# A change to a kernel

A Trainium2 kernel in raw Bass. Each change is traced through the code before it is run; then its result is given, and at the end why.

## The inputs

The reference program's inputs, by name, type and shape:

~~~text
x: float32 [128, 512]
src: int32 [2176]
dst: int32 [2176]
L0_gnn_W: float32 [8, 512, 64]
L0_gnn_a: float32 [8, 128, 1]
L0_ffn_r_w1: float32 [512, 128]
L0_ffn_r_b1: float32 [128]
L0_ffn_r_w2: float32 [128, 3]
L0_ffn_r_b2: float32 [3]
L0_ffn_wq0: float32 [512, 512]
L0_ffn_wk0: float32 [512, 512]
L0_ffn_wv0: float32 [512, 512]
L0_ffn_wo0: float32 [512, 512]
L0_ffn_wq1: float32 [512, 512]
L0_ffn_wk1: float32 [512, 256]
L0_ffn_wv1: float32 [512, 256]
L0_ffn_wo1: float32 [512, 512]
L0_ffn_wq2: float32 [512, 512]
L0_ffn_wk2: float32 [512, 64]
L0_ffn_wv2: float32 [512, 64]
L0_ffn_wo2: float32 [512, 512]
L1_gnn_norm1_g: float32 [512]
L1_gnn_norm1_b: float32 [512]
L1_gnn_norm2_g: float32 [512]
L1_gnn_norm2_b: float32 [512]
L1_gnn_W_conv: float32 [512, 512]
L1_gnn_b_conv: float32 [512]
L1_gnn_Wq: float32 [512, 512]
L1_gnn_Wk: float32 [512, 512]
L1_gnn_Wv: float32 [512, 512]
L1_gnn_Wo: float32 [512, 512]
L1_gnn_proj: float32 [256, 64]
L1_ffn_w_q: float32 [512, 512]
L1_ffn_keys: float32 [8, 256, 2, 32]
L1_ffn_weight_down_embed: float32 [2048, 512]
L1_ffn_weight_up_embed: float32 [2048, 512]
L2_gnn_virt_h: float32 [1, 512]
L2_gnn_virt_edge_index: int32 [2, 1]
L2_gnn_Wq: float32 [512, 512]
L2_gnn_Wk: float32 [512, 512]
L2_gnn_Wv: float32 [512, 512]
L2_gnn_bn_gamma: float32 [512]
L2_gnn_bn_beta: float32 [512]
L2_ffn_gate_Wk: float32 [512, 512]
L2_ffn_gate_bk: float32 [512]
L2_ffn_expert_queries: float32 [8, 512]
L2_ffn_Wqkv: float32 [8, 1536, 512]
L2_ffn_bqkv: float32 [8, 1536]
L2_ffn_Wo: float32 [8, 512, 512]
L2_ffn_bo: float32 [8, 512]
L2_ffn_g1: float32 [8, 512]
L2_ffn_be1: float32 [8, 512]
L2_ffn_W1: float32 [8, 64, 512]
L2_ffn_bf1: float32 [8, 64]
L2_ffn_W2: float32 [8, 512, 64]
L2_ffn_bf2: float32 [8, 512]
L2_ffn_g2: float32 [8, 512]
L2_ffn_be2: float32 [8, 512]
L3_gnn_W1: float32 [512, 512]
L3_gnn_b1: float32 [512]
L3_gnn_W2: float32 [512, 512]
L3_gnn_b2: float32 [512]
L3_gnn_W3: float32 [512, 512]
L3_gnn_b3: float32 [512]
L3_ffn_router_w: float32 [512, 8]
L3_ffn_router_b: float32 [8]
L3_ffn_Wi: float32 [8, 512, 2048]
L3_ffn_Wh: float32 [8, 512, 2048]
L3_ffn_b: float32 [8, 2048]
L3_ffn_Wo: float32 [8, 512, 512]
L3_ffn_bo: float32 [8, 512]
~~~

## The kernel

This version passes the check below. Parts that the changes do not touch are left out, as marked.

~~~python
from contextlib import ExitStack
import concourse.bass as bass
from concourse import mybir
F32 = mybir.dt.float32
BF16 = mybir.dt.bfloat16
I32 = mybir.dt.int32
U32 = mybir.dt.uint32
ALU = mybir.AluOpType
ACT = mybir.ActivationFunctionType
AX = mybir.AxisListType
P = 128
D = 512
CH = D // P
H = 8
DH = D // H
EDGES_PER_PARTITION = 2176 // P
EPS = 1e-5
SUBLAYERS = 8
PERF_N = 64
# ... lines 20 to 31 left out
DENSE_USED = {
    "l0_W": ("gqa_k_projected", 1),
    "perf_wq": ("perf_qk_projected", 1), "perf_wk": ("perf_qk_projected", 1), "perf_wv": ("perf_v_projected", 1),
    "conv": ("conv_h_projected", 1), "perf_wo": ("perf_o_projected", 2),
# ... lines 36 to 40 left out
DENSE = list(DENSE_USED)
SLOTS = 6
STEPS = {
    "gat_tensor_steps": [("gat_ht_projected", 2), ("gat_s_projected", 1), ("edges_counted", 1), ("gat_scored", 2),
# ... lines 45 to 51 left out
    "route_vector_steps": [("route_rows_ready", 1), ("route_mean_ready", 1), ("route_hidden_ready", 1), ("route_logits_ready", 1),
                           ("route_selected", 1), ("gcn_deg_ready", 1), ("adjacency_ready", 2), ("mean_sd_ready", 1),
                           ("gcn_sd_ready", 1)],
    "gqa_tensor_steps": [("gqa_q_projected", 1), ("gqa_k_projected", 1), ("gqa_scored", 2), ("gqa_v_projected", 1),
                         ("gqa_prob_transposed", 2), ("gqa_attended", 1)],
    "gqa_vector_steps": [("gqa_wq_copied", 4), ("gqa_k_ready", 1), ("gqa_max_ready", 2), ("gqa_prob_ready", 2),
# ... lines 58 to 73 stand in the diff
                          ("gate_scored", 1), ("gated_transposed", 1), ("be2_shared", 1)],
    "exph_vector_steps": [("exph_k_ready", 1), ("exph_clipped", 2), ("exph_weights_ready", 2), ("exph_h_ready", 1),
                          ("gate_max_ready", 1), ("gated_ready", 1), ("gated_t_ready", 1)],
    "exph_scalar_steps": [("exph_q_ready", 1), ("exph_exp_ready", 2), ("exph_v_ready", 1),
# ... lines 78 to 101 left out
def build(nc, A, out):
    ctx = ExitStack()
    signals = {}
    def sig(name):
        name = STEP_BASE.get(name, (name, 0))[0]
        if name not in signals:
            signals[name] = ctx.enter_context(nc.semaphore(name))
        return signals[name]
    def at(name, value):
        return sig(name), STEP_BASE.get(name, (name, 0))[1] + value
    with ctx:
        def sb(name, shape, dt=F32):
            return ctx.enter_context(nc.sbuf_tensor(name, shape, dt))
        ps = ctx.enter_context(nc.psum_tensor("ps", [P, 8, 512], F32))
        dense = sb("dense", [P, SLOTS, CH * D])
        ew = sb("ew", [P, 2, 4 * CH * D])
# ... lines 118 to 139 left out
        ident = sb("ident", [P, P])
        iota_i = sb("iota_i", [P, P], I32)
        iota_f = sb("iota_f", [P, P])
        minus_half = sb("minus_half", [P, CH])
        ones = sb("ones", [P, P])
        src_i = sb("src_i", [P, EDGES_PER_PARTITION], I32)
        dst_i = sb("dst_i", [P, EDGES_PER_PARTITION], I32)
        src_f = sb("src_f", [P, EDGES_PER_PARTITION])
        dst_f = sb("dst_f", [P, EDGES_PER_PARTITION])
        one_hot = ew[:, 1, 0:EDGES_PER_PARTITION * P].bitcast(BF16).rearrange("p (a t n) -> p a t n", a=2, n=P)
        cnt_sd = sb("cnt_sd", [P, P])
        gat_cap = sb("gat_cap", [P, P])
        mean_sd = sb("mean_sd", [P, P])
        gcn_sd = sb("gcn_sd", [P, P])
        mean_ds = sb("mean_ds", [P, P])
        gcn_ds = sb("gcn_ds", [P, P])
        mean_col = sb("mean_col", [P, 1])
# ... lines 157 to 160 left out
        y_t = sb("y_t", [P, CH, P])
        z_t = sb("z_t", [P, CH, P])
        acc = sb("acc", [P, D])
        qk_t = sb("qk_t", [P, 2 * CH, P])
        v = sb("v", [P, H * (DH + 1)])
        prob_store = sb("prob_store", [P, 4 * 4 * (DH + 1)])
        prob = prob_store[:, 0:H * P].rearrange("p (h n) -> p h n", h=H)
        prob_t = sb("prob_t", [P, H, P])
        ctxv = sb("ctxv", [P, D])
# ... lines 170 to 172 left out
        x1_t = sb("x1_t", [P, CH, P])
# ... lines 174 to 194 left out
        r_hcol = sb("r_hcol", [P, 1])
        r_p = sb("r_p", [1, 8])
        r_top = sb("r_top", [1, 8])
        selected = sb("selected", [1, 8], U32)
# ... lines 199 to 205 stand in the diff
        best = sb("best", [P, 4, TOPK])
        negbest = sb("negbest", [P, 4])
        picksum = sb("picksum", [P, H])
        pickinv = sb("pickinv", [P, H])
# ... lines 210 to 216 left out
        ew_slots = ew[:].rearrange("p u (k n) -> p (u k) n", k=4)
        gqa_wq_all = ew_slots[:, 0:3, :]
        gqa_wk_all = ew_slots[:].rearrange("p (k b) n -> p k b n", b=2)[:, 1:4, 1, :]
        gqa_wv, gqa_wo = (ew_slots[:, k, :].rearrange("p (c n) -> p c n", c=CH) for k in (4, 6))
        gqa_wq, gqa_wk = (tile.rearrange("p (m c n) -> p m c n", m=CH, c=CH) for tile in (big[:], dense[:, 0, :]))
        def l2_wqk(u):
            return ew[:, u, 0:2 * CH * D].rearrange("p (c n) -> p c n", c=CH)
        def l2_wv(u):
            return ew[:, u, 2 * CH * D:3 * CH * D].rearrange("p (c n) -> p c n", c=CH)
        def wo_of(u):
            return ew[:, u, 3 * CH * D:4 * CH * D].rearrange("p (c n) -> p c n", c=CH)
        def l3_rows(slot):
            return ew[:, slot // 4, slot % 4 * CH * D:(slot % 4 + 1) * CH * D] if slot < 8 else dense[:, slot - 8, :]
        def l3_w(n, j):
            return [l3_rows(slots[j]).rearrange("p (c n) -> p c n", c=CH) for slots in LSTM_SLOTS[n]]
        landed, so_far = {}, [0] * SLOTS
        for n, name in enumerate(DENSE):
            so_far[n % SLOTS] += 32 if name == "peer_tables" else 16
            landed[name] = so_far[n % SLOTS]
        def slot(name):
            return dense[:, DENSE.index(name) % SLOTS, :]
        def matrix(name, n=D):
# ... lines 239 to 248 stand in the diff
        peer_work, peer_work2 = (tile[:, :].rearrange("p (b n) -> p b n", b=2) for tile in (t1, h2))
        wide = big[:, :].rearrange("p (a n) -> p a n", a=2)
        kv_sb = prob_store[:, :].rearrange("p (b n) -> p b n", b=4)
        peer_all, peer_exp, peer_rest, peer_pick = (
            tile.rearrange("p (b n) -> p b n", b=4) for tile in (
                big[:, 0:4 * PICKS], big[:, 4 * PICKS:8 * PICKS], prob_t[:].rearrange("p h n -> p (h n)"),
                prob_store[:, 0:4 * PICKS]))
        h_t = (ctx_t, x1_t)
# ... lines 257 to 262 left out
        gathered_t = {2: z_t[:], 3: qk_t[:, 0:CH, :], 4: z_t[:]}
        routed_h = {2: x1, 3: h2, 4: x1}
        routed_out = {2: ctxv[:], 3: qk_t[:, CH:2 * CH, :].rearrange("p c n -> p (c n)"), 4: ctxv[:]}
        order = sb("order", [P, E], U32)
        def bank(b):
            return ps[:, b, :]
        def bank_heads(b):
            return ps[:, b, :].rearrange("p (h d) -> p h d", h=H)
        def ctx_half(copy, a):
            r = slice(DH * a, DH * a + DH)
            pt = ps[r, a, 0:CH * PERF_N].rearrange("p (c n) -> p c n", c=CH)
            copy(x1_t[r, :, 0:PERF_N], pt)
            return copy(x1_t[r, :, PERF_N:P], pt[:, :, PERF_N - 1:PERF_N].broadcast_to([DH, CH, P - PERF_N]))
# ... lines 276 to 279 left out
        def _(sp):
            def load_dense(name):
                n = DENSE.index(name)
                if n >= SLOTS:
                    done, value = DENSE_USED[DENSE[n - SLOTS]]
                    sp.wait_ge(*at(done, value))
                s = sig(f"dense_landed{n % SLOTS}")
                if name == "peer_tables":
                    sp.dma_start(peer_down, A["peer_down"][:, :, 0:PICKS]).then_inc(s, 16)
                    sp.dma_start(peer_up, A["peer_up"][0:PICKS, :].rearrange("(c p) n -> p c n", p=P)).then_inc(s, 16)
                elif name == "l0_W":
                    sp.dma_start(slot(name)[:, 0:CH * D // 2], A[name][:, 0:CH * D // 2]) \
                        .then_inc(sig("gat_w_first_landed"), 16)
                    sp.dma_start(slot(name)[:, CH * D // 2:], A[name][:, CH * D // 2:]).then_inc(s, 16)
                else:
                    sp.dma_start(slot(name), A[name].rearrange("p c n -> p (c n)")).then_inc(s, 16)
            def load_l2(e, u):
                sp.dma_start(l2_wqk(u), A["l2_wqk"][e]).then_inc(sig(f"l2_wqk_landed{u}"), 16)
                sp.dma_start(l2_wv(u), A["l2_wv"][e]).then_inc(sig(f"l2_wv_landed{u}"), 16)
                sp.dma_start(wo_of(u), A["l2_wo"][e]).then_inc(sig(f"l2_wo_landed{u}"), 16)
                sp.dma_start(ew1[:, u], A["l2_w1"][e]).then_inc(sig(f"l2_small_landed{u}"), 16)
                sp.dma_start(ew2[:, u], A["l2_w2"][e]).then_inc(sig(f"l2_small_landed{u}"), 16)
            def load_l2_rows(e, u):
                sp.dma_start(erows[:, u], A["l2_rows"][e].rearrange("(a r) n -> a r n", a=1)
                             .broadcast_to([P, 5, D])).then_inc(sig(f"l2_rows_landed{u}"), 16)
            def load_lstm(e, j, slot):
                sp.dma_start(l3_rows(slot), A["l3_w"][e][j]).then_inc(sig(f"l3_landed{slot}"), 16)
            def load_biases(e, u, rows):
                sp.dma_start(erows[rows, u, 0:3, :], A["l3_brow"][e].rearrange("(a r) n -> a r n", a=1)
                             .broadcast_to([rows.stop - rows.start, 3, D])).then_inc(sig(f"l3_biases_landed{u}"), 16)
# ... lines 310 to 340 stand in the diff
            load_l2(0, 0)
            load_dense(DENSE[SLOTS + 1])
            load_l2(1, 1)
            for name in DENSE[SLOTS + 2:]:
                load_dense(name)
            def reload_wqk(n):
                sp.wait_ge(*at("l2_qk_projected", n * 2 - 2))
                sp.dma_start(l2_wqk(n % 2), A["l2_wqk"][n]).then_inc(sig(f"l2_wqk_landed{n % 2}"), 16)
            def reload_wv(n):
                sp.wait_ge(*at("l2_v_projected", n - 1))
                sp.dma_start(l2_wv(n % 2), A["l2_wv"][n]).then_inc(sig(f"l2_wv_landed{n % 2}"), 16)
# ... lines 352 to 354 left out
            for n in range(2, E):
                u = n % 2
                sp.wait_ge(*at("l2_o_projected", n * 2 - 2))
                sp.dma_start(wo_of(u), A["l2_wo"][n]).then_inc(sig(f"l2_wo_landed{u}"), 16)
# ... lines 359 to 361 left out
                sp.dma_start(ew1[:, u], A["l2_w1"][n]).then_inc(sig(f"l2_small_landed{u}"), 16)
                sp.dma_start(ew2[:, u], A["l2_w2"][n]).then_inc(sig(f"l2_small_landed{u}"), 16)
# ... lines 364 to 378 left out
            low, high, whole = slice(0, DH), slice(DH, P), slice(0, P)
            def expert_of_rank(r):
                return sp.value_load(order[0:1, r:r + 1], min_val=0, max_val=E - 1)
# ... lines 382 to 441 left out
        def _(pool):
            pool.memset(ident[:], 0.0).then_inc(sig("pool_cleared"), 1)
            pool.memset(gat_r[:], 0.0).then_inc(sig("pool_cleared"), 1)
            pool.memset(minus_half[:], -0.5).then_inc(sig("const_ready"), 1)
            pool.memset(ones[:], 1.0).then_inc(sig("const_ready"), 1)
            pool.iota(iota_i[:], pattern=[[1, P]], base=0, channel_multiplier=0).then_inc(sig("iota_ready"), 1)
            pool.wait_ge(*at("pool_cleared", 2))
            pool.affine_select(out=ident[:], in_=ident[:], compare_op=ALU.not_equal, fill=1.0, base=0,
# ... lines 450 to 462 left out
                pool.wait_ge(*at("bn_var_ready", k + 1))
                pool.tensor_tensor(bn_rstd[:], bn_mv[:, :, 1], minus_half[:], ALU.pow).then_inc(sig("bn_rstd_ready"), 1)
            layer_norm_rstd(0)
# ... lines 466 to 473 stand in the diff
            layer_norm_rstd(3)
            def pair_sums(k):
                for h in (2 * k, 2 * k + 1):
# ... lines 477 to 484 left out
            def diagonal(k):
# ... lines 486 to 488 left out
                pool.tensor_scalar(x1_t[:, 0, :], ident[:], pickinv[:, 2 * k:2 * k + 1], None, ALU.mult) \
# ... lines 490 to 524 left out
            pool.affine_select(out=upper, in_=ones[:], compare_op=ALU.is_gt, fill=0.0, base=0,
# ... lines 526 to 530 left out
        def _(act):
            for tile, name in ((src_i[:], "src"), (dst_i[:], "dst")):
                act.dma_start(tile, A[name]).then_inc(sig("edges_landed"), 16)
            act.preload_act_table(ACT.Exp)
            def layer_norm_t(k):
                for half in range(2):
                    act.wait_ge(*at("y_transposed", 2 * k + half + 1))
                    last = nc.scalar.copy(y_t[:, 2 * half:2 * half + 2, :].rearrange("p c n -> p (c n)"),
                                          ps[:, 7 - half, 0:2 * P])
                last.then_inc(sig("y_t_ready"), 1)
            def exps(scores_max, done, n, scale, halves=range(2)):
                for a in halves:
                    act.wait_ge(*at(scores_max, n * 2 + (a + 1)))
                    for g in range(4):
                        s = 4 * a + g
                        last = nc.scalar.activation(prob[:, s, :], ps[:, 3 + a, g * P:(g + 1) * P], ACT.Exp,
# ... lines 547 to 549 left out
            for half in range(2):
                act.wait_ge(*at("gat_ht_projected", half + 1))
                nc.scalar.copy(qk_t[:, 2 * half:2 * half + 2, :].rearrange("p c n -> p (c n)"), ps[:, half, 0:2 * P]) \
                    .then_inc(sig("gat_ht_ready"), 1)
            for h in range(H):
                if h % 4 == 0:
                    act.wait_ge(*at("gat_max_ready", h // 4 + 1))
                nc.scalar.activation(prob[:, h, :], prob[:, h, :], ACT.Exp, bias=nmax[:, h:h + 1],
                                     accum_out=rsum[:, h:h + 1]).then_inc(sig("gat_prob_ready"), 1)
            act.wait_ge(*at("gat_prob_transposed", 2))
            nc.scalar.copy(prob_t[:, 4:8, :].rearrange("p h n -> p (h n)"), bank(6)).then_inc(sig("gat_prob_t_ready1"), 1)
            act.wait_ge(*at("gat_out_ready", 1))
            nc.scalar.activation(t1[:], ctxv[:], ACT.Exp, bias=small[:, 0:1], accum_out=small[:, 1:2]) \
# ... lines 563 to 567 left out
            act.wait_ge(*at("gqa_wk_landed", 48))
            act.wait_ge(*at("route_selected", 1))
            variant = act.value_load(selected[0:1, 0:1], min_val=0, max_val=2)
            for m in range(CH):
                nc.scalar.copy(gqa_wk[:, m].rearrange("p c n -> p (c n)"),
                               gqa_wk_all[:, bass.ds(variant, 1), m * CH * P:(m + 1) * CH * P]
                               .rearrange("p k n -> p (k n)")).then_inc(sig("gqa_wk_copied"), 1)
            act.wait_ge(*at("gqa_q_projected", 1))
            nc.scalar.copy(qk_t[:, 0:CH, :].rearrange("p c n -> p (c n)"), bank(0)).then_inc(sig("gqa_q_ready"), 1)
            exps("gqa_max_ready", "gqa_exps_ready", 0, DH ** -0.5)
            act.wait_ge(*at("gqa_prob_transposed", 2))
            nc.scalar.copy(prob_t[:, 4:8, :].rearrange("p h n -> p (h n)"), bank(7)).then_inc(sig("gqa_prob_t_ready1"), 1)
# ... lines 580 to 591 stand in the diff
                r = slice(DH * a, DH * a + DH)
                last = nc.scalar.copy(pair_v[r, :, a, 0:DH],
                                      ps[r, 1, :].rearrange("p (g a d) -> p g a d", g=4, a=2)[:, :, a, :])
            last.then_inc(sig("perf_v_ready"), 1)
            for w in (1, 0):
# ... lines 597 to 601 left out
                last.then_inc(sig("perf_exp_ready"), 1)
            act.wait_ge(*at("conv_h_projected", 1))
            nc.scalar.copy(ctxv[:], bank(3)).then_inc(sig("conv_h_ready"), 1)
            act.wait_ge(*at("perf_kv_done", 1))
            for k in (1, 3):
                nc.scalar.copy(kv_sb[:, k, :], ps[:, KV_BANKS[k], 0:4 * (DH + 1)]).then_inc(sig("perf_kv_ready_act"), 1)
            act.wait_ge(*at("perf_q_transposed", 1))
            nc.scalar.copy(prob_t[:, 4:8, :].rearrange("p h n -> p (h n)"), bank(5)).then_inc(sig("perf_q_t_ready1"), 1)
# ... lines 610 to 615 left out
            ctx_half(nc.scalar.copy, 1).then_inc(sig("perf_ctx_t_ready1"), 1)
            layer_norm_t(3)
            act.wait_ge(*at("peer_q_projected", 2))
            nc.scalar.mul(qk_t[:, 2:4, :].rearrange("p c n -> p (c n)"), ps[:, 5, 0:2 * P], (1.0 + EPS) ** -0.5) \
# ... lines 620 to 622 left out
            nc.scalar.activation(x1_t[:, 2:4, :].rearrange("p c n -> p (c n)"), ps[:, 5, 0:2 * P],
                                 ACT.Gelu_apprx_tanh).then_inc(sig("peer_gelu_ready"), 1)
            act.preload_act_table(ACT.Exp)
            def diagonal(k):
# ... lines 627 to 629 left out
                nc.scalar.mul(x1_t[:, 1, :], ident[:], pickinv[:, 2 * k + 1:2 * k + 2]).then_inc(sig("peer_diag_ready1"), 1)
            for k in range(H // 2):
# ... lines 632 to 635 left out
                if k == 2:
                    act.wait_ge(*at("gate_folded", 1))
                    nc.scalar.copy(ctxv[0:E, :], ps[0:E, 0, :]).then_inc(sig("gate_fold_ready"), 1)
# ... lines 639 to 647 left out
            nc.scalar.copy(qk_t[:, 0:CH, :].rearrange("p c n -> p (c n)"), bank(0)).then_inc(sig("exph_q_ready"), 1)
# ... lines 649 to 653 left out
            nc.scalar.copy(heads_v[:, :, 0:DH], bank_heads(2)).then_inc(sig("exph_v_ready"), 1)
# ... lines 655 to 661 left out
            def prob_t_copy(n):
                act.wait_ge(*at("l2_prob_transposed", n * 2 + 2))
                nc.scalar.copy(prob_t[:, 4:8, :].rearrange("p h n -> p (h n)"), bank(6)).then_inc(sig("l2_prob_t_ready1"), 1)
            def expert_act(n, b, has_next, has_second):
                act.wait_ge(*at("l2_attended", n + 1))
                nc.scalar.copy(ctx_t[:].rearrange("p c n -> p (c n)"), bank(b)).then_inc(sig("l2_ctx_t_ready"), 1)
# ... lines 668 to 673 left out
                nc.scalar.copy(x1_t[:].rearrange("p c n -> p (c n)"), bank(7)).then_inc(sig("l2_x1_t_ready"), 1)
# ... lines 675 to 680 left out
                nc.scalar.activation(h2[:], bank(7), ACT.Gelu).then_inc(sig("l2_h2_ready"), 1)
# ... lines 682 to 697 left out
            for k in range(3):
                act.wait_ge(*at("gcn_h_projected", 2 * k + 1))
                nc.scalar.copy(ctxv[:, 0:D // 2], ps[:, 0, 0:D // 2]).then_inc(sig("gcn_h_ready0"), 1)
# ... lines 701 to 727 left out
            def gathered_copy(n):
                act.wait_ge(*at("l3_gathered", routed_before(n) + 1))
                nc.scalar.copy(gathered_t[n].rearrange("p c n -> p (c n)"), bank(5)).then_inc(sig("l3_gathered_t_ready"), 1)
            def routed_h_copy(n):
                act.wait_ge(*at("l3_h_transposed", routed_before(n) + 1))
                nc.scalar.copy(h_t[n % 2][:].rearrange("p c n -> p (c n)"), bank(6)).then_inc(sig("l3_h_t_ready"), 1)
# ... lines 734 to 766 left out
        def _(pe):
            def weights(name):
                pe.wait_ge(*at(f"dense_landed{DENSE.index(name) % SLOTS}", landed[name]))
# ... lines 770 to 779 left out
            def project_term(b, in_t, w, c):
                return pe.matmul(bank(b), in_t[:, c, :], w[:, c, :], start=(c == 0), stop=(c == CH - 1))
            def project(b, in_t, w):
                for c in range(CH):
                    last = project_term(b, in_t, w, c)
                return last
            def project_t(b, in_t, w, chunks=CH, first=0, n=P):
                for m in range(chunks):
                    for c in range(CH):
                        last = pe.matmul(ps[:, b, m * n:(m + 1) * n], w[:, c, (first + m) * P:(first + m + 1) * P],
                                         in_t[:, c, 0:n], start=(c == 0), stop=(c == CH - 1))
                return last
# ... lines 792 to 813 left out
            def residual_first(banks, updated):
                pe.wait_ge(*at("x_updated", updated))
                for half, b in enumerate(banks):
                    pe.matmul(ps[:, b, 0:D // 2], ident[:], x[:, half * D // 2:(half + 1) * D // 2], start=True, stop=False)
            def residual_project(banks, in_t, w, chunks):
                for half, b in enumerate(banks):
# ... lines 820 to 823 left out
            def residual_quarters(banks, updated):
                pe.wait_ge(*at("x_updated", updated))
                for c, b in enumerate(banks):
                    pe.matmul(ps[:, b, 0:P], ident[:], x[:, c * P:(c + 1) * P], start=True, stop=False)
            def residual_transposed(banks, first):
                for c, b in enumerate(banks):
                    pe.wait_ge(*at("bn_out_ready", first + c + 1))
                    pe.matmul(ps[:, b, 0:P], z_t[:, c, :], ident[:], start=False, stop=True) \
                        .then_inc(sig("residual_summed"), 1)
            def transpose_rows(b, rows):
                for c in range(CH):
                    last = pe.transpose(ps[:, b, c * P:(c + 1) * P], rows[:, c * P:(c + 1) * P], ident[:])
                return last
# ... lines 837 to 842 left out
            for m in range(CH):
                if m == 2:
                    weights("l0_W")
                for c in range(CH):
                    last = pe.matmul(ps[:, m // 2, m % 2 * P:(m % 2 + 1) * P], gat_w[:, m, c, :], y_t[:, c, :],
# ... lines 848 to 851 left out
            for c in range(CH):
                if c % 2 == 0:
                    pe.wait_ge(*at("gat_ht_ready", c // 2 + 1))
                last = pe.matmul(ps[0:F2, 2, 0:P], attn_a[:, c, :], qk_t[:, c, :], start=(c == 0), stop=(c == CH - 1))
            last.then_inc(sig("gat_s_projected"), 1)
            pe.wait_ge(*at("one_hot_ready", 2))
            for t in range(EDGES_PER_PARTITION):
                last = pe.matmul(ps[:, 5, 0:P], one_hot[:, 0, t, :], one_hot[:, 1, t, :],
                                 start=(t == 0), stop=(t == EDGES_PER_PARTITION - 1))
            last.then_inc(sig("edges_counted"), 1)
            for a in range(2):
                pe.wait_ge(*at("gat_lr_ready", 2 + a))
                pe.matmul(ps[:, 3 + a, :], gat_l[:], gat_r[:, 4 * a:4 * a + 4, :], start=True, stop=True) \
                    .then_inc(sig("gat_scored"), 1)
            for c in range(CH):
                last = pe.matmul(bank(0).rearrange("p (m n) -> p m n", m=CH), y_t[:, c, :], gat_w[:, :, c, :],
# ... lines 868 to 871 left out
            for h in range(H):
                if h >= 4:
                    pe.wait_ge(*at("gat_prob_ready", h + 1))
                last = pe.transpose(ps[:, 5 + h // 4, h % 4 * P:(h % 4 + 1) * P], prob[:, h, :], ident[:])
# ... lines 876 to 901 left out
            pe.transpose(ps[:, 5, 0:P], cnt_sd[:], ident[:]).then_inc(sig("counts_transposed"), 1)
            keep_clock(1, times=9)
            pe.wait_ge(*at("y_t_ready", 2))
            def project_copied(b, w, copied):
                for m in range(CH):
                    pe.wait_ge(*at(copied, m + 1))
                    for c in range(CH):
                        last = pe.matmul(ps[:, b, m * P:(m + 1) * P], w[:, m, c, :], y_t[:, c, :],
                                         start=(c == 0), stop=(c == CH - 1))
                return last
            project_copied(0, gqa_wq, "gqa_wq_copied").then_inc(sig("gqa_q_projected"), 1)
            pe.wait_ge(*at("adjacency_ready", 2))
            pe.transpose(ps[:, 6, 0:P], mean_ds[:], ident[:])
            pe.transpose(ps[:, 6, P:2 * P], gcn_ds[:], ident[:]).then_inc(sig("adjacency_transposed"), 1)
            project_copied(1, gqa_wk, "gqa_wk_copied").then_inc(sig("gqa_k_projected"), 1)
            pe.wait_ge(*at("gqa_wv_landed", 16))
            project_term(2, y_t, gqa_wv, 0)
# ... lines 919 to 921 left out
            for c in range(1, CH):
                last = project_term(2, y_t, gqa_wv, c)
# ... lines 924 to 929 left out
            attend(4, "gqa_prob_t_ready0", "gqa_prob_t_ready1", 0).then_inc(sig("gqa_attended"), 1)
            residual_first((2, 3), 1)
            pe.wait_ge(*at("gqa_ctx_t_ready", 1))
            pe.wait_ge(*at("gqa_wo_landed", 16))
            residual_project((2, 3), ctx_t, gqa_wo, CH)
            keep_clock(7, times=7)
            layer_norm_transpose(2)
# ... lines 937 to 983 stand in the diff
            for m in range(2):
                for g in range(4):
                    last = pe.matmul(ps[:, KV_BANKS[2 * m + g // 2], g % 2 * pair:(g % 2 + 1) * pair],
# ... lines 987 to 990 left out
            for g in range(4):
                for m in range(2):
                    s = 2 * g + m
                    last = pe.transpose(ps[:, 4 + s // 4, s % 4 * P:(s % 4 + 1) * P],
                                        wide[:, 0, g * PERF_M + m * P:g * PERF_M + (m + 1) * P], ident[:])
            last.then_inc(sig("perf_q_transposed"), 1)
            pe.wait_ge(*at("conv_h_ready", 1))
            pe.wait_ge(*at("mean_sd_ready", 1))
            for c in range(CH):
                last = pe.matmul(ps[:, 3, c * P:(c + 1) * P], ctxv[:, c * P:(c + 1) * P], mean_sd[:],
# ... lines 1001 to 1003 left out
            pe.wait_ge(*at("perf_kv_ready_act", 2))
# ... lines 1005 to 1014 left out
            for a in range(2):
                r = slice(DH * a, DH * a + DH)
                for g in range(4):
                    last = pe.matmul(ps[r, a, g * PERF_N:(g + 1) * PERF_N], ctxv[r, g * DH:(g + 1) * DH], ident[r, r],
# ... lines 1019 to 1023 left out
            weights("perf_wo")
            for half in range(2):
                project_t(3 + 2 * half, x1_t, matrix("perf_wo"), chunks=2, first=2 * half) \
# ... lines 1027 to 1035 left out
            project_t(0, y_t, matrix("peer_wq"), chunks=2).then_inc(sig("peer_q_projected"), 1)
            project_t(5, y_t, matrix("peer_wq"), chunks=2, first=2).then_inc(sig("peer_q_projected"), 1)
            pe.wait_ge(*at("peer_q_ready", 1))
            pe.wait_ge(*at("late_params_landed", 160))
            for r in range(4):
                rows = slice(32 * r, 32 * r + 32)
# ... lines 1042 to 1086 left out
            project_t(0, y_t, matrix("exph_wq")).then_inc(sig("exph_q_projected"), 1)
            weights("exph_wk")
            project_t(1, y_t, matrix("exph_wk")).then_inc(sig("exph_k_projected"), 1)
# ... lines 1090 to 1111 left out
            transpose_rows(0, ctxv).then_inc(sig("exph_h_transposed"), 1)
# ... lines 1113 to 1171 left out
            def expert_h2(n, u):
                pe.wait_ge(*at("l2_h1_ready", n + 1))
                pe.matmul(bank(7), h1_t[:], ew2[:, u, :], start=True, stop=True).then_inc(sig("l2_h2_projected"), 1)
# ... lines 1175 to 1208 left out
            pe.transpose(ps[0:E, 7, 0:P], gated[:], ident[:]).then_inc(sig("gated_transposed"), 1)
            expert_v(0, (2, 3))
            pe.wait_ge(*at("gated_t_ready", 1))
            pe.matmul(bank(7), gated_t[:], be2[:], start=True, stop=True).then_inc(sig("be2_shared"), 1)
# ... lines 1213 to 1349 left out
            pe.transpose(ps[0:E, 5, 0:P], gated[:], ident[:]).then_inc(sig("lstm_gated_transposed"), 1)
            lstm_gates(0, (2,))
            pe.wait_ge(*at("lstm_gated_t_ready", 1))
            pe.matmul(bank(7), gated_t[:], lstm_bo[:], start=True, stop=True).then_inc(sig("lstm_bo_shared"), 1)
# ... lines 1354 to 1380 left out
        def _(dve):
# ... lines 1382 to 1392 left out
            def layer_norm_routed(k):
# ... lines 1394 to 1398 left out
                dve.tensor_scalar(t1[:], x[:], ln_mv[:, 0:1], None, ALU.subtract).then_inc(sig("route_rows_ready"), 1)
# ... lines 1400 to 1426 left out
            def batch_norm(k, in_t, gamma, beta):
# ... lines 1428 to 1438 left out
                dve.tensor_tensor(bn_shift[:], cols[:, beta, :], bn_shift[:], ALU.subtract)
                settle()
                for c in range(CH):
                    dve.tensor_scalar(z_t[:, c, :], in_t[:, c, :], bn_scale[:, c:c + 1], bn_shift[:, c:c + 1],
                                      ALU.mult, ALU.add).then_inc(sig("bn_out_ready"), 1)
            def maxima(scored, done, n, scale):
                for a in range(2):
                    s = slice(4 * a, 4 * a + 4)
                    dve.wait_ge(*at(scored, n * 2 + (a + 1)))
                    dve.tensor_reduce(nmax[:, s], bank_chunks(3 + a), AX.X, ALU.max, negate=True)
                    settle()
                    dve.tensor_scalar(nmax_s[:, s], nmax[:, s], scale, None, ALU.mult).then_inc(sig(done), 1)
            def normalise(exps_done, done, n, halves=range(2)):
                for a in halves:
                    s = slice(4 * a, 4 * a + 4)
# ... lines 1454 to 1456 left out
                    dve.tensor_tensor(prob[:, s, :], prob[:, s, :], rinv[:, s].unsqueeze(2).broadcast_to([P, 4, P]),
# ... lines 1458 to 1469 left out
            layer_norm(0)
            dve.wait_ge(*at("edges_landed", 32))
            dve.wait_ge(*at("iota_ready", 1))
            dve.tensor_copy(src_f[:], src_i[:])
            dve.tensor_copy(dst_f[:], dst_i[:])
            dve.tensor_copy(iota_f[:], iota_i[:])
            settle()
            for k, ends in enumerate((src_f, dst_f)):
                dve.tensor_tensor(one_hot[:, k, :, :],
                                  iota_f[:].unsqueeze(1).broadcast_to([P, EDGES_PER_PARTITION, P]),
                                  ends[:].unsqueeze(2).broadcast_to([P, EDGES_PER_PARTITION, P]),
                                  ALU.is_equal).then_inc(sig("one_hot_ready"), 1)
            dve.wait_ge(*at("gat_s_projected", 1))
            dve.tensor_copy(gat_l[0:H], ps[0:H, 2, 0:P]).then_inc(sig("gat_lr_ready"), 1)
            dve.wait_ge(*at("gat_r_ready", 2))
            for a in range(2):
# ... lines 1486 to 1488 left out
            dve.wait_ge(*at("edges_counted", 1))
            dve.wait_ge(*at("const_ready", 3))
            dve.tensor_copy(cnt_sd[:], ps[:, 5, 0:P]).then_inc(sig("counts_ready"), 1)
            dve.tensor_tensor(gat_cap[:], ps[:, 5, 0:P], ident[:], ALU.add)
# ... lines 1493 to 1497 left out
            for a in range(2):
                s = slice(4 * a, 4 * a + 4)
                dve.wait_ge(*at("gat_scored", a + 1))
                dve.tensor_tensor(prob[:, s, :], bank_chunks(3 + a), gat_cap[:].unsqueeze(1).broadcast_to([P, 4, P]),
                                  ALU.min)
                settle()
                dve.scalar_tensor_tensor(prob[:, s, :], prob[:, s, :], 0.2, prob[:, s, :], ALU.mult, ALU.max)
                settle()
                dve.tensor_reduce(nmax[:, s], prob[:, s, :], AX.X, ALU.max, negate=True).then_inc(sig("gat_max_ready"), 1)
            dve.wait_ge(*at("gat_h_projected", 1))
            dve.tensor_copy(v[:, 0:D], bank(0)).then_inc(sig("gat_h_ready"), 1)
            dve.wait_ge(*at("gat_prob_transposed", 1))
            dve.tensor_copy(prob_t[:, 0:4, :].rearrange("p h n -> p (h n)"), bank(5)).then_inc(sig("gat_prob_t_ready0"), 1)
# ... lines 1511 to 1514 left out
            dve.tensor_tensor(ctxv[:].rearrange("p (h d) -> p h d", h=H), bank_heads(0),
                              rinv[:].unsqueeze(2).broadcast_to([P, H, DH]), ALU.mult)
            settle()
            dve.tensor_reduce(small[:, 0:1], ctxv[:], AX.X, ALU.max, negate=True).then_inc(sig("gat_out_ready"), 1)
# ... lines 1519 to 1532 left out
            dve.tensor_reduce(small[0:1, 0:1], r_p[0:1, 0:3], AX.X, ALU.max, negate=True) \
# ... lines 1534 to 1541 left out
            dve.max_index(selected[:], r_top[:], r_p[0:1, :]).then_inc(sig("route_selected"), 1)
            dve.wait_ge(*at("gqa_wq_landed", 48))
            dve.wait_ge(*at("route_selected", 1))
            variant = dve.value_load(selected[0:1, 0:1], min_val=0, max_val=2)
            for m in range(CH):
                dve.tensor_copy(gqa_wq[:, m].rearrange("p c n -> p (c n)"),
                                gqa_wq_all[:, bass.ds(variant, 1), m * CH * P:(m + 1) * CH * P]
                                .rearrange("p k n -> p (k n)")).then_inc(sig("gqa_wq_copied"), 1)
            dve.wait_ge(*at("counts_transposed", 1))
            dve.tensor_reduce(deg_col[:], ps[:, 5, 0:P], AX.X, ALU.add)
            dve.tensor_tensor(gcn_ds[:], ps[:, 5, 0:P], ident[:], ALU.add)
# ... lines 1553 to 1565 left out
            dve.tensor_copy(qk_t[:, CH:, :].rearrange("p c n -> p (c n)"), bank(1)).then_inc(sig("gqa_k_ready"), 1)
# ... lines 1567 to 1569 left out
            dve.tensor_copy(v[:, 0:D], bank(2)).then_inc(sig("gqa_v_ready"), 1)
            dve.wait_ge(*at("gqa_prob_transposed", 1))
            dve.tensor_copy(prob_t[:, 0:4, :].rearrange("p h n -> p (h n)"), bank(5)).then_inc(sig("gqa_prob_t_ready0"), 1)
            dve.wait_ge(*at("gqa_attended", 1))
            dve.memset(v[:], 0.0)
            settle()
            for a in range(2):
# ... lines 1577 to 1598 stand in the diff
            dve.wait_ge(*at("perf_k_products", 1))
            row_maxima(small[:, 4:8], 1)
            dve.wait_ge(*at("perf_kmax_transposed", 1))
            dve.tensor_reduce(perf_k2[:], ps[0:4, 2, P:2 * P].rearrange("g (a n) -> g a n", a=2), AX.X, ALU.max)
            settle()
            dve.tensor_copy(perf_r[:], perf_k2[:].unsqueeze(2).broadcast_to([4, 2, PERF_N])) \
                .then_inc(sig("perf_kmax_rows_ready"), 1)
# ... lines 1606 to 1612 stand in the diff
            settle()
            dve.scalar_tensor_tensor(small[:, 16:20], ps[:, 0, 0:4], -0.5, small[:, 8:12], ALU.mult, ALU.subtract) \
                .then_inc(sig("perf_bias_ready0"), 1)
            for w in (1, 0):
                dve.wait_ge(*at("perf_exp_ready", 2 - w))
# ... lines 1618 to 1623 left out
            dve.tensor_copy(prob_t[:, 0:4, :].rearrange("p h n -> p (h n)"), bank(4)).then_inc(sig("perf_q_t_ready0"), 1)
            dve.wait_ge(*at("conv_t_ready", 1))
            dve.tensor_tensor(ctx_t[:], ctx_t[:], y_t[:], ALU.add)
            dve.wait_ge(*at("perf_attended", 1))
            halves = [slice(DH * a, DH * a + DH) for a in range(2)]
            num = [ps[r, 4:8:3, 0:4 * (DH + 1)].rearrange("p b (g a e) -> p b g a e", g=2, a=2)[:, :, :, a, :]
                   for a, r in enumerate(halves)]
            for a, r in enumerate(halves):
# ... lines 1632 to 1636 left out
            for a, r in enumerate(halves):
                last = dve.tensor_tensor(
                    ctxv[r, 0:4 * DH].rearrange("p (b g d) -> p b g d", b=2, g=2), num[a][:, :, :, 0:DH],
# ... lines 1640 to 1651 left out
            dve.tensor_scalar(qk_t[:, 0:2, :].rearrange("p c n -> p (c n)"), ps[:, 0, 0:2 * P], (1.0 + EPS) ** -0.5, None,
# ... lines 1653 to 1715 left out
            dve.tensor_copy(qk_t[:, CH:, :].rearrange("p c n -> p (c n)"), bank(1)).then_inc(sig("exph_k_ready"), 1)
# ... lines 1717 to 1755 left out
            def v_bias(n, u, it):
                dve.wait_ge(*at(f"l2_rows_landed{u}", it * 16 + 16))
                dve.wait_ge(*at("l2_v_projected", n + 1))
                dve.tensor_tensor(v[:, 0:D], bank(2), erows[:, u, BV, :], ALU.add).then_inc(sig("l2_v_ready"), 1)
# ... lines 1760 to 1767 left out
            def prob_t_copy(n):
                dve.wait_ge(*at("l2_prob_transposed", n * 2 + 1))
                dve.tensor_copy(prob_t[:, 0:4, :].rearrange("p h n -> p (h n)"), bank(5)).then_inc(sig("l2_prob_t_ready0"), 1)
# ... lines 1771 to 1840 left out
            dve.tensor_tensor(acc[:], x[:], bank(7), ALU.add).then_inc(sig("l2_h2_ready"), 1)
# ... lines 1842 to 1850 left out
            for k in range(3):
                dve.wait_ge(*at("gcn_h_projected", 2 * k + 2))
                dve.tensor_copy(ctxv[:, D // 2:], ps[:, 2, 0:D // 2]).then_inc(sig("gcn_h_ready1"), 1)
# ... lines 1854 to 1913 left out
            def lstm_hidden(n):
                rows = routed_h[n][:] if n in routed_h else h_t[n % 2][:].rearrange("p c n -> p (c n)")
# ... lines 1916 to 1932 left out
            def routed_out_copy(n):
# ... lines 1934 to 1936 left out
                dve.tensor_copy(routed_out[n], bank(3 + n % 2)).then_inc(sig("l3_expert_added"), 1)
# ... lines 1938 to 1950 left out
            dve.tensor_tensor(acc[:], x[:], bank(7), ALU.add).then_inc(sig("lstm_bo_added"), 1)
# ... lines 1952 to 2061 left out
~~~

## The check

Each version is built for the chip and then run in the instruction-level simulator with its race detector on. The run must end, and the outputs must be finite and agree with the reference within bounds. A version can fail by a data race, a semaphore race, a deadlock, NaN or inf, wrong values, a read of memory that it has not written, or a refusal by the build. The simulator fills memory that was never written with NaN and refuses most reads of bytes that still belong to an earlier tile.

## Change 1, to the kernel above

~~~diff
--- before.py
+++ after.py
@@ -58,16 +58,15 @@
                          ("gqa_v_ready", 1), ("gqa_prob_t_ready0", 1)],
     "gqa_scalar_steps": [("gqa_wk_copied", 4), ("gqa_q_ready", 1), ("gqa_exps_ready", 2), ("gqa_prob_t_ready1", 1),
                          ("gqa_ctx_t_ready", 1)],
-    "gps_tensor_steps": [("perf_qk_projected", 1), ("perf_qk_transposed", 1), ("perf_v_projected", 1), ("perf_k_products", 1),
-                         ("perf_q_products", 1), ("perf_diag_summed", 1), ("perf_kmax_transposed", 1),
-                         ("perf_kmax_spread", 1), ("conv_h_projected", 1),
+    "gps_tensor_steps": [("perf_qk_projected", 1), ("perf_v_projected", 1), ("perf_k_products", 1), ("perf_diag_summed", 1),
+                         ("perf_kmax_transposed", 1), ("perf_q_products", 1), ("perf_kmax_spread", 1), ("conv_h_projected", 1),
                          ("perf_kv_done", 1), ("perf_q_transposed", 1), ("conv_mixed", 1), ("perf_attended", 1),
                          ("perf_ctx_transposed", 1), ("perf_o_projected", 2)],
-    "gps_vector_steps": [("perf_rows_ready", 1), ("perf_sq_ready", 1), ("perf_t_ready", 2),
+    "gps_vector_steps": [("perf_rows_ready", 1), ("perf_t_scaled", 2), ("perf_t_ready", 1), ("perf_sq_ready", 1),
                          ("perf_kmax_ready", 1), ("perf_kmax_rows_ready", 1), ("perf_bias_ready1", 1),
                          ("perf_qmax_ready", 1), ("perf_bias_ready0", 1), ("perf_features_ready", 2),
                          ("perf_kv_ready", 2), ("perf_q_t_ready0", 1), ("perf_ctx_ready", 1), ("perf_ctx_t_ready0", 1)],
-    "gps_scalar_steps": [("perf_qk_ready", 1), ("perf_t_ready_act", 2), ("perf_v_ready", 1), ("perf_exp_ready", 2), ("conv_h_ready", 1), ("perf_kv_ready_act", 2),
+    "gps_scalar_steps": [("perf_v_ready", 1), ("perf_exp_ready", 2), ("conv_h_ready", 1), ("perf_kv_ready_act", 2),
                          ("perf_q_t_ready1", 1), ("conv_t_ready", 1), ("perf_ctx_t_ready1", 1)],
     "exph_tensor_steps": [("exph_q_projected", 1), ("exph_k_projected", 1), ("exph_scored", 2), ("exph_v_projected", 1),
                           ("exph_attended", 1), ("exph_h_transposed", 1),
@@ -199,7 +198,6 @@
         small = sb("small", [P, 32])
         perf_r = sb("perf_r", [4, 2, PERF_N])
         perf_k2 = sb("perf_k2", [4, 2])
-        perf_sums = sb("perf_sums", [P, H])
         topv = sb("topv", [P, 4, TOPK])
         topi = sb("topi", [P, 4, TOPK], U32)
         topif = sb("topif", [P, 4, TOPK])
@@ -239,10 +237,6 @@
             return slot(name)[:, 0:CH * n].rearrange("p (c n) -> p c n", c=CH)
         peer_down = slot("peer_tables")[:, 0:CH * PICKS].rearrange("p (c n) -> p c n", c=CH)
         peer_up = slot("peer_tables")[:, CH * PICKS:CH * PICKS + 2 * D].rearrange("p (c n) -> p c n", c=2)
-        def perf_block(w, a):
-            r = slice(DH * a, DH * a + DH)
-            return (qk_t[r, CH * w:CH * w + CH, PERF_N * a:PERF_N * (a + 1)],
-                    ps[r, 3, :].rearrange("p (g w n) -> p g w n", g=CH, w=2)[:, :, w, :])
         heads_v = v[:, :].rearrange("p (h e) -> p h e", h=H)
         pair_v = v[:, :].rearrange("p (g a e) -> p g a e", g=4, a=2)
         hd = ctxv[:, :].rearrange("p (g a d) -> p g a d", g=4, a=2)
@@ -310,31 +304,31 @@
             sp.dma_start(x[:], A["x"]).then_inc(sig("x_landed"), 16)
             load_dense("l0_W")
             sp.dma_start(attn_a, A["gat_a"]).then_inc(sig("gat_a_landed"), 16)
-            for name in DENSE[1:SLOTS]:
-                load_dense(name)
+            for n in range(3):
+                sp.dma_start(gqa_wq_all[:, n, :], A["gqa_wq"][n]).then_inc(sig("gqa_wq_landed"), 16)
             for tile, name in ((r_w1[:], "r_w1"), (r_w2[:], "r_w2"), (r_b1[:], "r_b1")):
                 sp.dma_start(tile, A[name]).then_inc(sig("router_landed"), 16)
             sp.dma_start(r_b2[:], A["r_b2"]).then_inc(sig("router_landed"), 16)
             for n in range(3):
-                sp.dma_start(gqa_wq_all[:, n, :], A["gqa_wq"][n]).then_inc(sig("gqa_wq_landed"), 16)
+                sp.dma_start(gqa_wk_all[:, n, :], A["gqa_wk"][n]).then_inc(sig("gqa_wk_landed"), 16)
+            for name in DENSE[1:SLOTS]:
+                load_dense(name)
             sp.dma_start(cols[:], A["cols"]).then_inc(sig("params_landed"), 16)
             sp.dma_start(proj_t[0:DH], A["proj_t"]).then_inc(sig("params_landed"), 16)
             sp.dma_start(proj_t[DH:P], A["proj_t"]).then_inc(sig("params_landed"), 16)
+            sp.wait_ge(*at("edges_counted", 1))
+            sp.wait_ge(*at("route_selected", 1))
+            variant = sp.value_load(selected[0:1, 0:1], min_val=0, max_val=2)
+            for tile, name in ((gqa_wv, "wv"), (gqa_wo, "wo")):
+                sp.dma_start(tile.rearrange("p c n -> p (c n)"), A[f"gqa_{name}"][variant]) \
+                    .then_inc(sig(f"gqa_{name}_landed"), 16)
             for tile, name in ((keys_t[:], "keys_t"), (bqk[:], "bqk"), (bf1[:], "bf1"), (eq_t[:], "eq_t"),
                                (be2[:], "be2"), (router_w[:], "router_w"), (lstm_b[:], "lstm_b"),
                                (lstm_bo[:], "lstm_bo")):
                 sp.dma_start(tile, A[name][0] if name == "keys_t" else A[name]).then_inc(sig("late_params_landed"), 16)
             sp.dma_start(gcn_b3[:], A["gcn_b3"].broadcast_to([P, D])).then_inc(sig("late_params_landed"), 16)
             sp.dma_start(router_b[:], A["router_b"].broadcast_to([P, E])).then_inc(sig("late_params_landed"), 16)
-            sp.wait_ge(*at("edges_counted", 1))
-            for n in range(3):
-                sp.dma_start(gqa_wk_all[:, n, :], A["gqa_wk"][n]).then_inc(sig("gqa_wk_landed"), 16)
             load_l2_rows(0, 0)
-            sp.wait_ge(*at("route_selected", 1))
-            variant = sp.value_load(selected[0:1, 0:1], min_val=0, max_val=2)
-            for tile, name in ((gqa_wv, "wv"), (gqa_wo, "wo")):
-                sp.dma_start(tile.rearrange("p c n -> p (c n)"), A[f"gqa_{name}"][variant]) \
-                    .then_inc(sig(f"gqa_{name}_landed"), 16)
             load_l2_rows(1, 1)
             load_dense(DENSE[SLOTS])
             sp.wait_ge(*at("residual_summed", 2))
@@ -466,8 +460,6 @@
             layer_norm_rstd(1)
             pool.wait_ge(*at("gcn_deg_ready", 1))
             pool.tensor_tensor(dis_col[:], deg_col[:], minus_half[:, 0:1], ALU.pow).then_inc(sig("gcn_dis_ready"), 1)
-            pool.wait_ge(*at("gqa_attended", 1))
-            pool.memset(qk_t[:], 0.0).then_inc(sig("perf_blocks_cleared"), 1)
             layer_norm_rstd(2)
             batch_norm_rstd(0)
             batch_norm_rstd(1)
@@ -580,12 +572,6 @@
             act.wait_ge(*at("gqa_attended", 1))
             nc.scalar.copy(ctx_t[:].rearrange("p c n -> p (c n)"), bank(4)).then_inc(sig("gqa_ctx_t_ready"), 1)
             layer_norm_t(2)
-            act.wait_ge(*at("perf_qk_projected", 1))
-            nc.scalar.mul(ctxv[:], bank(0), DH ** -0.25).then_inc(sig("perf_qk_ready"), 1)
-            act.wait_ge(*at("perf_blocks_cleared", 1))
-            act.wait_ge(*at("perf_qk_transposed", 1))
-            for w in (1, 0):
-                nc.scalar.copy(*perf_block(w, 0)).then_inc(sig("perf_t_ready_act"), 1)
             act.wait_ge(*at("perf_v_projected", 1))
             act.wait_ge(*at("v_cleared", 1))
             for a in range(2):
@@ -937,47 +923,33 @@
             pe.wait_ge(*at("y_t_ready", 3))
             pe.wait_ge(*at("x_updated", 2))
             weights("perf_wq")
+            project_t(0, y_t, matrix("perf_wq"))
             weights("perf_wk")
-            for c in range(CH):
-                for w, name in enumerate(("perf_wq", "perf_wk")):
-                    last = pe.matmul(ps[DH * w:DH * w + DH, 0, :], y_t[:, c, 0:PERF_N], matrix(name)[:, c, :],
-                                     start=(c == 0), stop=(c == CH - 1))
-            last.then_inc(sig("perf_qk_projected"), 1)
+            project_t(3, y_t, matrix("perf_wk")).then_inc(sig("perf_qk_projected"), 1)
             pe.wait_ge(*at("perf_rows_ready", 1))
             weights("perf_wv")
-            project_term(1, x1_t, matrix("perf_wv"), 0)
-            project_term(1, x1_t, matrix("perf_wv"), 1)
-            pe.wait_ge(*at("perf_qk_ready", 1))
-            transpose_rows(3, ctxv).then_inc(sig("perf_qk_transposed"), 1)
-            project_term(1, x1_t, matrix("perf_wv"), 2)
-            project_term(1, x1_t, matrix("perf_wv"), 3).then_inc(sig("perf_v_projected"), 1)
+            project(1, x1_t, matrix("perf_wv")).then_inc(sig("perf_v_projected"), 1)
+            pe.wait_ge(*at("perf_t_ready", 1))
             pe.wait_ge(*at("params_landed", 48))
             def performer_products(w):
-                pe.wait_ge(*at("perf_t_ready", 2 - w))
-                pe.wait_ge(*at("perf_t_ready_act", 2 - w))
                 for g in range(4):
                     last = pe.matmul(ps[:, 4 + 2 * w + g // 2, (g % 2) * PERF_M:(g % 2 + 1) * PERF_M],
                                      qk_t[:, 4 * w + g, :], proj_t[:], start=True, stop=True)
                 last.then_inc(sig("perf_k_products" if w else "perf_q_products"), 1)
             performer_products(1)
-            performer_products(0)
-            for w in range(2):
-                rows = slice(DH * w, DH * w + DH)
-                for a in range(2):
-                    last = pe.matmul(ps[DH * a:DH * a + DH, 2 * w, 0:4], ident[rows, rows],
-                                     perf_sums[rows, :].rearrange("p (g a) -> p a g", a=2)[:, a, :], start=True, stop=True)
+            pe.wait_ge(*at("perf_sq_ready", 1))
+            for s in range(8):
+                last = pe.matmul(ps[:, 0, s:s + 1], prob[:, s, :], ones[:, 0:1], start=True, stop=True)
             last.then_inc(sig("perf_diag_summed"), 1)
-            pe.wait_ge(*at("bn_out_ready", CH))
-            weights("conv")
-            project_term(3, z_t, matrix("conv"), 0)
             pe.wait_ge(*at("perf_kmax_ready", 1))
             pe.transpose(ps[0:4, 2, P:2 * P], small[:, 4:8], ident[:]).then_inc(sig("perf_kmax_transposed"), 1)
-            project_term(3, z_t, matrix("conv"), 1)
+            performer_products(0)
             pe.wait_ge(*at("perf_kmax_rows_ready", 1))
             pe.matmul(ps[:, 2, 2 * P:2 * P + 4], perf_r[:].rearrange("g a n -> g (a n)"), ident[0:4, 0:4],
                       start=True, stop=True).then_inc(sig("perf_kmax_spread"), 1)
-            project_term(3, z_t, matrix("conv"), 2)
-            project_term(3, z_t, matrix("conv"), 3).then_inc(sig("conv_h_projected"), 1)
+            pe.wait_ge(*at("bn_out_ready", CH))
+            weights("conv")
+            project(3, z_t, matrix("conv")).then_inc(sig("conv_h_projected"), 1)
             pe.wait_ge(*at("perf_features_ready", 1))
             pe.wait_ge(*at("perf_v_ready", 1))
             pair = 2 * (DH + 1)
@@ -1577,22 +1549,24 @@
                 last = dve.memset(pair_v[DH * a:DH * a + DH, :, a, DH:DH + 1], 1.0)
             last.then_inc(sig("v_cleared"), 1)
             residual_norm(2, 0, residual_halves((2, 3)), residual_halves((2, 3)))
+            dve.memset(qk_t[:], 0.0)
             dve.wait_ge(*at("y_t_ready", 3))
             dve.tensor_copy(x1_t[:].rearrange("p c (a n) -> p c a n", a=2),
                             y_t[:, :, 0:PERF_N].unsqueeze(2).broadcast_to([P, CH, 2, PERF_N])).then_inc(sig("perf_rows_ready"), 1)
             dve.wait_ge(*at("params_landed", 48))
             node_statistics(y_t)
             batch_norm(0, y_t, N1G, N1B)
-            dve.wait_ge(*at("perf_qk_ready", 1))
-            squares = prob_store[:, 0:D]
-            dve.tensor_tensor(squares, ctxv[:], ctxv[:], ALU.mult)
-            settle()
-            dve.tensor_reduce(perf_sums[:], squares.rearrange("p (h d) -> p h d", h=H), AX.X, ALU.add) \
-                .then_inc(sig("perf_sq_ready"), 1)
-            dve.wait_ge(*at("perf_blocks_cleared", 1))
-            dve.wait_ge(*at("perf_qk_transposed", 1))
-            for w in (1, 0):
-                dve.tensor_copy(*perf_block(w, 1)).then_inc(sig("perf_t_ready"), 1)
+            dve.wait_ge(*at("perf_qk_projected", 1))
+            for a in range(2):
+                r = slice(DH * a, DH * a + DH)
+                for w in range(2):
+                    last = dve.tensor_scalar(qk_t[r, CH * w:CH * w + CH, PERF_N * a:PERF_N * (a + 1)],
+                                             ps[r, 3 * w, :].rearrange("p (s n) -> p s n", s=CH)[:, :, 0:PERF_N],
+                                             DH ** -0.25, None, ALU.mult)
+                last.then_inc(sig("perf_t_scaled"), 1)
+            settle()
+            dve.memset(small[:, 3:4], 0.0).then_inc(sig("perf_t_ready"), 1)
+            dve.tensor_tensor(prob[:], qk_t[:], qk_t[:], ALU.mult).then_inc(sig("perf_sq_ready"), 1)
             def row_maxima(out, w):
                 dve.tensor_reduce(out, ps[:, 4 + 2 * w:6 + 2 * w, :].rearrange("p b (g m) -> p (b g) m", m=PERF_M),
                                   AX.X, ALU.max).then_inc(sig("perf_kmax_ready" if w else "perf_qmax_ready"), 1)
@@ -1606,7 +1580,7 @@
             dve.wait_ge(*at("perf_kmax_spread", 1))
             dve.tensor_copy(small[:, 12:16], ps[:, 2, 2 * P:2 * P + 4])
             settle()
-            dve.scalar_tensor_tensor(small[:, 20:24], ps[:, 2, 0:4], -0.5, small[:, 12:16], ALU.mult, ALU.subtract) \
+            dve.scalar_tensor_tensor(small[:, 20:24], ps[:, 0, 4:8], -0.5, small[:, 12:16], ALU.mult, ALU.subtract) \
                 .then_inc(sig("perf_bias_ready1"), 1)
             dve.wait_ge(*at("perf_q_products", 1))
             row_maxima(small[:, 8:12], 0)
~~~

### Trace

1. The diff, in order.
   - Step tables: `perf_qk_transposed`, `perf_qk_ready` and `perf_t_ready_act` go; `perf_t_scaled` (2) is new; `perf_t_ready` falls to 1; the tensor and vector lists are reordered.
   - `perf_sums` and `perf_block` are removed.
   - SP queue: the three `gqa_wq` loads move up; the three `gqa_wk` loads move up, above `sp.wait_ge(*at("edges_counted", 1))`; the wv/wo loads move ahead of the late parameters; `load_l2_rows(0, 0)` moves down. Touches `ew`, `gqa_wq_landed`, `gqa_wk_landed`.
   - Pool: the `qk_t` memset and its `gqa_attended` wait go.
   - ACT: the scaled copy of bank 0, two block copies and their waits go.
   - PE: q and k are projected transposed into banks 0 and 3; products, diagonal sums and conv are reordered; diagonal sums go to bank 0 columns 0-7.
   - DVE: memset of `qk_t`, four scaled copies, `prob` squares, and a bias read from bank 0 columns 4-7.

2. Step tables against the code. PE increments after the change: `perf_qk_projected`, `perf_v_projected`, `perf_k_products`, `perf_diag_summed`, `perf_kmax_transposed`, `perf_q_products`, `perf_kmax_spread`, `conv_h_projected`. That is the new list order. DVE: rows 1, scaled 1+1 (one per `a`), t_ready 1, sq_ready 1, then kmax. The order and counts agree. `DENSE_USED` still names `perf_qk_projected` and `conv_h_projected`, both still incremented.

3. SP: `gqa_wq` early. `gqa_wq_all = ew_slots[:, 0:3, :]` is slots 0 to 2 of `ew`, unit 0, elements 0 to 6143. Does an early reader or writer share them? `one_hot` is in unit 1, so this load does not meet it. The DVE reader waits `gqa_wq_landed` 48 = 3 x 16. Closed for the printed users.

4. SP: `gqa_wk` early. Which bytes? `ew` is `[P, 2, 4 * CH * D]`, with CH * D = 2048, so unit u has 8192 fp32 and `ew_slots` has 8 slots of 2048. `rearrange("p (k b) n -> p k b n", b=2)[:, 1:4, 1, :]` takes slot 2k + 1 for k = 1, 2, 3: slots 3, 5, 7. Slot 5 is unit 1, elements 2048 to 4095.

   The edge one-hots: `one_hot = ew[:, 1, 0:EDGES_PER_PARTITION * P].bitcast(BF16)`. EDGES_PER_PARTITION is 2176 // 128 = 17, so the range is unit 1, elements 0 to 2175. That is all of slot 4 and 2176 - 2048 = 128 fp32 elements of slot 5.

   In bf16 terms the view has 2 x 17 x 128 = 4352 elements. The shared part is 4096 to 4351; less 2176 for a = 1 this is 1920 to 2175, which is t = 15 and t = 16 of the destination one-hots. So the n = 1 load of `gqa_wk` (slot 5) writes the same 512 bytes per partition as those two.

5. Is anything ordering them? Before the change the three loads stood after `sp.wait_ge(*at("edges_counted", 1))`, and PE increments that on the last matmul that reads `one_hot` (t = 16). After it, the SP sequence is `x`, `load_dense("l0_W")`, `gat_a`, three wq, four router tensors, three wk, then the dense loads and parameters, and only then the wait. `load_dense` waits only when `n >= SLOTS`; `l0_W` is not shown with its index, but it is loaded before `DENSE[1:SLOTS]`, so it is index 0 and has no wait. No wait therefore precedes the wk loads on SP in this stretch.

   The other side: DVE writes `one_hot[:, k, :, :]` for k = 0, 1 after `layer_norm(0)`, `edges_landed` 32 and `iota_ready` 1. Nothing printed there names `gqa_wk_landed`. PE reads after `one_hot_ready` 2 only. `gqa_wk_landed` 48 is awaited by ACT just before its `gqa_wk` copies, much later.

   Could `layer_norm(0)` order it, through `x_landed`? That load is issued earlier than wk, and the Trainium skill's DMA page says that completion is not in issue order; even if it were, x landing says nothing of a later DMA. So the DMA write to slot 5 and the DVE write (k = 1) of the same bytes are unordered, and so are the DMA write and the PE reads at t = 15, 16.

   Either landing does damage as well. If wk lands last but before the PE reads, the counts take weight bits; if DVE writes last, ACT may later copy slot 5 with 0/1 patterns in place of weights in variant 1. The absent ordering itself is the fault, on every schedule.

6. wv and wo: slots 4 and 6. Slot 4 is under `one_hot`, but these two stay after `edges_counted` and `route_selected`. Sound.

7. Pool's removed memset. It waited `gqa_attended`. The new `dve.memset(qk_t[:], 0.0)` follows `residual_norm(2, ...)` on DVE, which consumes banks (2, 3) that PE fills after its gqa score matmuls; the residual helper's body is left out, but DVE itself waits `gqa_attended` 1 earlier in program order, which carries the same ordering.

8. PE into banks 0 and 3. `project_t(0, ...)` and `project_t(3, ...)` come after `y_t_ready` 3 and `x_updated` 2. Bank 3 was read by DVE's residual norm; `x_updated` 2 follows that norm's last read of it. Each writes four 128-column groups, 512 fp32, one bank. Every column group is started and stopped before the next starts, so cleared bits harm none.

9. DVE scaled copies: `ps[r, 3 * w, :]` gives banks 0 and 3; view `[64, 4, 64]` into `qk_t[r, 4w:4w+4, 64a:64a+64]`, same shape and same start partition. One PSUM tensor input each. The memset is separated from them by the statistics and `batch_norm`, whose printed part contains `settle()`; its body is left out.

10. `perf_t_ready` sits on the memset of `small[:, 3:4]` after `settle()`. PE then reads `qk_t` for products. `prob` squares read `qk_t` only, which nothing writes there; `prob` is 8 x 128 = 1024 of 1040 columns in `prob_store`. PE waits `perf_sq_ready` before reading.

11. Diagonal sums overwrite bank 0 columns 0 to 7, after `perf_sq_ready`, past the DVE reads of bank 0. Bias 1 reads columns 4 to 7 (keys, w = 1) and bias 0 columns 0 to 3. Both follow `perf_kmax_spread`, later on PE than the sums, and matmuls complete in program order by the skill's TensorE page. Conv into bank 3 comes after the scaled copies, through `perf_t_ready`.

12. Weighing. The performer rewrite is consistent on the printed lines. The moved `gqa_wk` loads are not: slot 5 overlaps the last 128 words of `one_hot`, and the wait that kept them apart now comes after the load. It is met early, in the first sublayer, and does not depend on timing. Any value damage would follow from the same overlap and be met later. The forecast is that the race detector reports the DMA into `ew` against the one-hot accesses.

Verdict before the run: it fails with a data race (chance of passing: 4 in 100).

### Result

The version failed with a data race.

~~~text
RaceCondition: Single-core race (core 0)
WRITE(ew) without proper synchronization with prior op WRITE(ew) that updates gqa_wk_landed to 32, but this WRITE only waited on gqa_wk_landed >= 0. The prior op is SDMA packets on HWDGE queue of SP (qSPDynamicHW) engines 0,1,2,3,4,5,6,7,8,9,10,11,12,13,14,15 (#12 on engine 0).
Prior Instruction I-64 :  SP DMACopy out=[dt.float32@ew_set+10240:[[16384, 128], [1, 2048]]] in=[dt.float32@in_gqa_wk_set+262144:[[2048, 128], [1, 2048]]] queue=qSPDynamicHW mode=Copy oob_is_err=True cce_op=AluOpType.bypass single_packet=False ant_dge_precooked=True  update:S[gqa_wk_landed]+=16
Current Instruction I-2871 : DVE TensorTensor out=[dt.bfloat16@ew_set+18560:[[32768, 128], [1, 2176]]] in=[dt.float32@iota_f_set:[[128, 128], [0, 17], [1, 128]], dt.float32@dst_f_set:[[17, 128], [1, 17], [0, 128]]] op=AluOpType.is_equal  update:S[gat_vector_steps]++1
~~~

## Trying a fix

Steps 4 and 5 found this: I-64, bringing `gqa_wk_landed` to 32, is the `n = 1` load at `ew` element 10240; I-2871 writes bf16 18560 to 20735, fp32 9280 to 10367. Only that load must wait for `edges_counted`; slots 3 and 7 miss `one_hot`.

~~~diff
--- before.py
+++ after.py
@@ -310,5 +310,5 @@
                 sp.dma_start(tile, A[name]).then_inc(sig("router_landed"), 16)
             sp.dma_start(r_b2[:], A["r_b2"]).then_inc(sig("router_landed"), 16)
-            for n in range(3):
+            for n in (0, 2):
                 sp.dma_start(gqa_wk_all[:, n, :], A["gqa_wk"][n]).then_inc(sig("gqa_wk_landed"), 16)
             for name in DENSE[1:SLOTS]:
@@ -318,4 +318,5 @@
             sp.dma_start(proj_t[DH:P], A["proj_t"]).then_inc(sig("params_landed"), 16)
             sp.wait_ge(*at("edges_counted", 1))
+            sp.dma_start(gqa_wk_all[:, 1, :], A["gqa_wk"][1]).then_inc(sig("gqa_wk_landed"), 16)
             sp.wait_ge(*at("route_selected", 1))
             variant = sp.value_load(selected[0:1, 0:1], min_val=0, max_val=2)
~~~

`edges_counted` follows the last PE read of `one_hot`, and PE waited for both DVE writes, so the slot 5 load is ordered after every use. Three loads still total 48, ACT's wait. The remaining risks are a left-out view of `ew` under slots 3 or 7, and a fault in the performer rewrite that this race hid. The printed rewrite looks consistent, so passing is likely. Chance of passing: 82 in 100.

The patched version passed the check.

The run confirms that the deferred slot 5 load cures the race and that the performer rewrite passes beside it; the patched version was not run on a chip. The loads of slots 3 and 7 stay early, while the `n = 1` load gives up its early start. "Only that load must wait" holds for this layout.

## Why change 1 failed

The rule is that a DMA into bytes which another engine's instructions still use through another view of the same buffer has to be issued after a wait that follows the last of those uses. Before the change `sp.wait_ge(*at("edges_counted", 1))` did this for all three `gqa_wk` loads. A DVE wait on the load would only have ordered DVE's overwrite of the weights.

A chip is exposed too: the Trainium skill's DMA page makes the completion semaphore the ordering a kernel author has, and nothing waits on it before these accesses. Either the counts or the key weights of variant 1 can be damaged; not run.

The trace in hindsight. Steps 4 and 5 decided it, and their findings hold. One clause of step 5 is wrong without effect: the index of `l0_W` is shown, since it is the first key of `DENSE_USED` and `DENSE = list(DENSE_USED)`, so it is 0. The trace listed both the DMA against the DVE write and the DMA against the PE reads; the message names the first pair.

The patched version keeps the performer rewrite and the early loads of slots 3 and 7, so in the simulator the doubts of steps 3 and 7 to 11 are settled; on a chip they are not run. Steps 7, 8 and 9 leaned partly on helper bodies that are left out.

To carry over. When a load is moved above a wait, work out the element range of its destination against every other view of the same buffer; a bitcast scratch view may run a little past the slot it seems to fill, and the skipped wait may have been the only order between them.
